# A change to a kernel

A Trainium2 kernel in Tile. Each change is traced through the code before it is run; then its result is given, and at the end why.

## The inputs

From the reference program:

~~~python
kernel_name = 'mk_decoder_preln_d2_seqx_r8_1fea44'
~~~

The reference program's inputs, by name, type and shape:

~~~text
x: float32 [4, 256, 256]
ctx_1024: float32 [4, 256, 128]
L0_attn_Wq: float32 [256, 256]
L0_attn_Wk: float32 [64, 256]
L0_attn_Wv: float32 [64, 256]
L0_attn_Wo: float32 [256, 256]
L0_xattn_in_proj_w: float32 [256, 128]
L0_xattn_conv_w: float32 [256, 1, 4]
L0_xattn_conv_b: float32 [256]
L0_xattn_x_proj_w: float32 [40, 256]
L0_xattn_dt_proj_w: float32 [256, 8]
L0_xattn_dt_proj_b: float32 [256]
L0_xattn_A_log: float32 [256, 16]
L0_xattn_D: float32 [256]
L0_ffn_gate_w: float32 [704, 256]
L0_ffn_up_w: float32 [704, 256]
L0_ffn_down_w: float32 [256, 704]
L0_ffn_gate_s: float32 [704]
L0_ffn_up_s: float32 [704]
L0_ffn_down_s: float32 [256]
L1_attn_w_qkv: float32 [3072, 256]
L1_attn_w_o: float32 [256, 2048]
L1_attn_qn_g: float32 [128]
L1_attn_qn_b: float32 [128]
L1_attn_kn_g: float32 [128]
L1_attn_kn_b: float32 [128]
L1_xattn_in_proj_w: float32 [256, 128]
L1_xattn_conv_w: float32 [256, 4]
L1_xattn_conv_b: float32 [256]
L1_xattn_x_proj_w: float32 [40, 256]
L1_xattn_dt_proj_w: float32 [256, 8]
L1_xattn_dt_proj_b: float32 [256]
L1_xattn_A_log: float32 [256, 16]
L1_xattn_D: float32 [256]
L1_ffn_Wr: float32 [32, 256]
L1_ffn_br: float32 [32]
L1_ffn_W1: float32 [32, 128, 256]
L1_ffn_W2: float32 [32, 256, 128]
L1_ffn_Ws1: float32 [256, 256]
L1_ffn_Ws2: float32 [256, 256]
~~~

## The kernel

This version passes the check below. Parts that the changes do not touch are left out, as marked.

~~~python
import math
from contextlib import ExitStack
import concourse.bass as bass
import concourse.tile as tile
from concourse import mybir
from concourse.masks import make_identity
from concourse._compat import with_exitstack
F32 = mybir.dt.float32
AF = mybir.ActivationFunctionType
ALU = mybir.AluOpType
AX = mybir.AxisListType
P = 128
B, S, HID = 4, 256, 256
NT = B * S // P
TOK = B * S
M_CONVW, M_CONVB, M_DTB, M_D, M_ALOG, M_COLS = 0, 8, 10, 12, 14, 46
P_GATES, P_UPS, P_COLS = 2 * M_COLS, 2 * M_COLS + 6, 2 * M_COLS + 12
R_DOWNS, R_BR, R_QG, R_QB, R_KG, R_KB, R_COLS = 0, 256, 288, 416, 544, 672, 800
C_COS0, C_SIN0, C_MASK0, C_COS1, C_SIN1, C_MASK1, C_COLS = 0, 64, 128, 512, 768, 1024, 1408
INTER = 704
NIC = 6
NH1, NKV1, D1 = 16, 4, 128
NE, EM = 32, 128
NEG = -1.0e30
SOFTCAP = 30.0
E_LOW = math.exp(-SOFTCAP)
@with_exitstack
def decoder_kernel(
    ctx: ExitStack,
    tc: tile.TileContext,
# ... lines 31 to 54 left out
):
    nc = tc.nc
    mm = nc.tensor.matmul
    cpool = ctx.enter_context(tc.tile_pool(name="cpool", bufs=1))
    small = ctx.enter_context(tc.tile_pool(name="small", bufs=4))
    work = ctx.enter_context(tc.tile_pool(name="work", bufs=2))
    psum = []
    def ps():
        return psum[-1].tile([P, 512], F32, tag="ps", name="ps")
    x = cpool.tile([P, NT, HID], F32, name="x")
    x_tok = x_in.rearrange("(t p) d -> p t d", p=P)
    cst = cpool.tile([P, C_COLS], F32, name="cst")
    par = cpool.tile([P, P_COLS], F32, name="par")
    row = cpool.tile([P, R_COLS], F32, name="row")
    ctxT = cpool.tile([P, TOK], F32, name="ctxT")
    wqkv1 = cpool.tile([P, 2, 3072], F32, name="wqkv1")
    mw = []
    for l in range(2):
        mw.append(
            (
                cpool.tile([P, 256], F32, name=f"inproj{l}"),
                cpool.tile([P, 2, 40], F32, name=f"xproj{l}"),
                cpool.tile([8, 256], F32, name=f"dtproj{l}"),
            )
        )
    ident = cpool.tile([P, P], F32, name="ident")
    make_identity(nc, ident)
    nhalf = cpool.tile([P, 24], F32, name="nhalf")
    nc.gpsimd.memset(nhalf, -0.5)
    dpool = ctx.enter_context(tc.tile_pool(name="dpool", bufs=1, space=bass.MemoryType.DRAM))
# ... lines 85 to 90 left out
        for dst, s in zip(mw[l], src):
            nc.scalar.dma_start(out=dst, in_=s)
    nc.scalar.dma_start(out=row, in_=rows.to_broadcast([P, R_COLS]))
    def ln_stats(srcs):
        n = len(srcs)
        mv = small.tile([P, n, 2], F32, tag="ln_mv", name="ln_mv")
        for i, s in enumerate(srcs):
            st = small.tile([P, 6], F32, tag="ln_st", name="ln_st")
            nc.vector.bn_stats(st, s)
            nc.vector.bn_aggr(mv[:, i, :], st)
        rs = small.tile([P, n], F32, tag="ln_rs", name="ln_rs")
        nc.vector.tensor_scalar(rs, mv[:, :, 1], 1e-5, None, ALU.add)
        nc.gpsimd.tensor_tensor(rs, rs, nhalf[:, 0:n], ALU.pow)
        return mv, rs
    def ln_transposed(b, dst):
        mv, rs = ln_stats([x[:, 2 * b + c, :] for c in range(2)])
        pt = ps()
        for c in range(2):
            xn = work.tile([P, HID], F32, tag="xn", name="xn")
            nc.vector.tensor_scalar(
                xn, x[:, 2 * b + c, :], mv[:, c, 0:1], rs[:, c : c + 1], ALU.subtract, ALU.mult
            )
            for f in range(2):
                nc.tensor.transpose(
                    pt[:, f * 256 + c * P : f * 256 + (c + 1) * P], xn[:, f * P : (f + 1) * P], ident
                )
        nc.scalar.copy(dst, pt.rearrange("p (f t) -> p f t", f=2))
    front = ctx.enter_context(tc.tile_pool(name="front", bufs=1))
    scan = ctx.enter_context(tc.tile_pool(name="scan", bufs=3))
    y_of = {}
    def tmp(name):
        return front.tile([P, 2 * (S + 3)], F32, tag="tmp", name=name, bufs=4)
    def mamba_front(l, bp):
        inproj, xproj, dtproj = mw[l]
        o = l * M_COLS
        cols = slice(bp * 512, (bp + 1) * 512)
        u = front.tile([P, 2, 512], F32, tag="u", name="u")
        dt = front.tile([P, 2, 512], F32, tag="dt", name="dt", bufs=2)
        du = front.tile([P, 2, 512], F32, tag="du", name="du", bufs=2)
        y = front.tile([P, 2, 512], F32, tag="y", name="y", bufs=2)
        xdbl = front.tile([40, 512], F32, tag="xdbl", name="xdbl")
        negA = front.tile([P, 32], F32, tag="negA", name="negA", bufs=2)
        bc = dpool.tile([32, 512], F32, name=f"bc{l}{bp}")
        for c in range(2):
            xp = tmp("xp").rearrange("p (b t) -> p b t", b=2)
            nc.gpsimd.memset(xp[:, :, 0:3], 0.0)
            pi = ps()
            mm(pi, lhsT=inproj[:, c * P : (c + 1) * P], rhs=ctxT[:, cols], start=True, stop=True)
            nc.scalar.copy(xp[:, :, 3 : S + 3], pi.rearrange("p (b t) -> p b t", b=2))
            cv = tmp("cv")[:, 0:512].rearrange("p (b t) -> p b t", b=2)
            w = o + M_CONVW + 4 * c
# ... lines 142 to 152 left out
        px = ps()
        for c in range(2):
            mm(px[0:40, :], lhsT=xproj[:, c, :], rhs=u[:, c, :], start=(c == 0), stop=(c == 1))
        nc.scalar.copy(xdbl, px[0:40, :])
        nc.sync.dma_start(out=bc, in_=xdbl[8:40, :])
        nc.scalar.activation(negA, par[:, o + M_ALOG : o + M_ALOG + 32], AF.Exp)
        nc.vector.tensor_scalar(negA, negA, 1e-25, -1.0, ALU.max, ALU.mult)
        parts = []
        for c in range(2):
            bias = par[:, o + M_DTB + c : o + M_DTB + c + 1]
            pd = ps()
            mm(pd, lhsT=dtproj[:, c * P : (c + 1) * P], rhs=xdbl[0:8, :], start=True, stop=True)
            e, e1 = tmp("sp_e")[:, 0:512], tmp("sp_e1")[:, 0:512]
            nc.scalar.activation(e, pd, AF.Abs, bias=bias)
            nc.scalar.activation(dt[:, c, :], pd, AF.Relu, bias=bias)
            nc.scalar.activation(e, e, AF.Exp, scale=-1.0)
            nc.vector.tensor_scalar(e1, e, 1.0, None, ALU.add)
            parts.append((c, e, e1))
        for c, e, e1 in parts:
# ... lines 172 to 180 left out
            )
        y_of[l, bp] = y
        return dt, du, y, negA, bc
    def mamba_scan(parts, psd):
        dt, du, y, negA, bc = parts
        for n in range(16):
            bt = scan.tile([P, 512], F32, tag="bt", name="bt")
            ct = scan.tile([P, 512], F32, tag="ct", name="ct")
            for dst, r in ((bt, n), (ct, 16 + n)):
                nc.sync.dma_start(out=dst, in_=bc[r : r + 1, :].to_broadcast([P, 512]))
            for c in range(2):
                a = c * 16 + n
                h = psd.tile([P, 512], F32, tag="h", name="h")
                nc.scalar.activation(h, dt[:, c, :], AF.Exp, scale=negA[:, a : a + 1])
                db = scan.tile([P, 512], F32, tag="db", name="db")
                nc.gpsimd.tensor_mul(db, bt, du[:, c, :])
                nc.vector.tensor_tensor_scan(h, h, db, 0.0, ALU.mult, ALU.add)
                hc = scan.tile([P, 512], F32, tag="hc", name="hc", bufs=2)
                nc.vector.tensor_mul(hc, h, ct)
                nc.gpsimd.tensor_add(y[:, c, :], y[:, c, :], hc)
            yield
    def run(gen, steps=99):
        for _ in range(steps):
            if next(gen, "end") == "end":
                break
    def mamba_gate(l, b):
        mv, rs = ln_stats([x[:, 2 * b + c, :] for c in range(2)])
        nb = small.tile([P, 2], F32, tag="g_nb", name="g_nb")
        nc.vector.scalar_tensor_tensor(nb, mv[:, :, 0], -1.0, rs, ALU.mult, ALU.mult)
        pt = ps()
        for c in range(2):
            sz = work.tile([P, S], F32, tag="sz", name="sz")
            nc.scalar.activation(
                sz, x[:, 2 * b + c, :], AF.Silu, bias=nb[:, c : c + 1], scale=rs[:, c : c + 1]
            )
            yg = work.tile([P, S], F32, tag="yg", name="yg")
            nc.gpsimd.tensor_mul(yg, y_of[l, b // 2][:, c, (b % 2) * S : (b % 2 + 1) * S], sz)
            for lh in range(2):
                nc.tensor.transpose(
                    pt[:, lh * 256 + c * P : lh * 256 + (c + 1) * P],
                    yg[:, lh * P : (lh + 1) * P],
                    ident,
                )
        xb = x[:, 2 * b : 2 * b + 2, :]
        nc.vector.tensor_add(xb, xb, pt.rearrange("p (t d) -> p t d", t=2))
    stage_a = ctx.enter_context(ExitStack())
    psum_a = [
        stage_a.enter_context(tc.tile_pool(name=n, bufs=k, space=bass.MemoryType.PSUM))
        for n, k in (("psp", 5), ("psd", 3))
    ]
    psum.append(psum_a[0])
    with ExitStack() as ph:
        wp = ph.enter_context(tc.tile_pool(name="a0w", bufs=1))
        ap = ph.enter_context(tc.tile_pool(name="a0", bufs=2))
        wqkv0 = wp.tile([P, 2, 384], F32, name="wqkv0")
        nc.sync.dma_start(out=wqkv0, in_=wqkv0_in)
        wo0 = wp.tile([P, 2, HID], F32, name="wo0")
        nc.sync.dma_start(out=wo0, in_=wo0_in)
        e_low = wp.tile([P, P], F32, name="e_low")
        nc.gpsimd.memset(e_low, E_LOW)
        far = wp.tile([P, 384], F32, name="far")
        nc.vector.tensor_scalar(far, cst[:, C_MASK0 : C_MASK0 + 384], 1.0, 500.0, ALU.subtract, ALU.mult)
        def attention0(b):
            xnT = work.tile([P, 2, S], F32, tag="xnT", name="xnT")
            ln_transposed(b, xnT)
            r = ap.tile([P, 2, 12, 32], F32, tag="r", name="r")
            rr = ap.tile([P, 2, 10, 32], F32, tag="rr", name="rr")
            for c in range(2):
                pq = ps()
                for f in range(2):
                    mm(
                        pq[:, 0:384],
                        lhsT=xnT[:, f, c * P : (c + 1) * P],
                        rhs=wqkv0[:, f, :],
# ... lines 255 to 271 left out
            mean = small.tile([P, 24], F32, tag="a0_mean", name="a0_mean")
# ... lines 273 to 276 left out
            sq = ap.tile([P, 24, 32], F32, tag="sq", name="sq")
            nc.scalar.activation(sq, rf, AF.Square)
            rs = small.tile([P, 2, 12], F32, tag="a0_rs", name="a0_rs")
# ... lines 280 to 283 left out
            qn = ap.tile([P, 2, 8, 32], F32, tag="qn", name="qn")
            krep = ap.tile([P, 2, 2, 4, 32], F32, tag="krep", name="krep")
            vn = ap.tile([P, 2, 2, 33], F32, tag="vn", name="vn")
# ... lines 287 to 293 left out
            qkT = ap.tile([P, 4, S], F32, tag="qkT", name="qkT")
            for c in range(2):
                nc.vector.tensor_mul(
                    krep[:, c],
                    r[:, c, 8:10, :].unsqueeze(2).to_broadcast([P, 2, 4, 32]),
                    rs[:, c, 8:10].unsqueeze(2).unsqueeze(3).to_broadcast([P, 2, 4, 32]),
                )
                pt = ps()
                for g in range(2):
                    nc.tensor.transpose(
                        pt[:, g * P : (g + 1) * P],
                        qn[:, c, 4 * g : 4 * g + 4, :].rearrange("p h d -> p (h d)"),
                        ident,
# ... lines 307 to 315 left out
            at = ap.tile([P, 2, 8, 32], F32, tag="at", name="at")
            for g in range(2):
                pr = ap.tile([P, 4, 384], F32, tag="pr", name="pr")
                for j in range(4):
                    hp = slice(32 * j, 32 * j + 32)
                    psc = ps()
                    mm(psc[:, 0:384], lhsT=ident, rhs=far, start=True, stop=False)
                    mm(psc[:, 0:256], lhsT=qkT[hp, 2 + g, 0:P], rhs=qkT[hp, g, :], start=False, stop=False)
                    mm(
                        psc[:, 256:384],
                        lhsT=qkT[hp, 2 + g, P:256],
# ... lines 327 to 330 left out
                    nc.scalar.activation(
                        pr[:, j, :], psc[:, 0:384], AF.Tanh, scale=256.0 / (math.sqrt(32.0) * SOFTCAP)
                    )
                nc.scalar.activation(pr, pr, AF.Exp, scale=SOFTCAP)
                po = ps()
                po4 = po[:, 0:264].rearrange("p (c j d) -> p c j d", c=2, j=4)
                mm(
                    po4[:, 0],
                    lhsT=e_low,
# ... lines 340 to 348 left out
                rden = small.tile([P, 2, 4], F32, tag="rden", name="rden")
                nc.vector.reciprocal(rden, po4[:, :, :, 32])
                nc.vector.tensor_mul(
                    at[:, :, 4 * g : 4 * g + 4, :],
                    po4[:, :, :, 0:32],
                    rden.unsqueeze(3).to_broadcast([P, 2, 4, 32]),
                )
            attnT = ap.tile([P, 2, S], F32, tag="attnT", name="attnT")
            pt = ps()
            for g in range(2):
                for c in range(2):
                    k = 2 * g + c
                    nc.tensor.transpose(
                        pt[:, k * P : (k + 1) * P],
                        at[:, c, 4 * g : 4 * g + 4, :].rearrange("p h d -> p (h d)"),
                        ident,
                    )
            nc.scalar.copy(attnT, pt.rearrange("p (g t) -> p g t", g=2))
            pout = ps()
            for c in range(2):
                for g in range(2):
                    mm(
                        pout[:, c * 256 : (c + 1) * 256],
                        lhsT=attnT[:, g, c * P : (c + 1) * P],
# ... lines 373 to 376 left out
            xb = x[:, 2 * b : 2 * b + 2, :]
            nc.vector.tensor_add(xb, xb, pout.rearrange("p (t d) -> p t d", t=2))
        s00 = mamba_scan(mamba_front(0, 0), psum_a[1])
        attention0(0)
        attention0(1)
        s01 = mamba_scan(mamba_front(0, 1), psum_a[1])
        attention0(2)
        attention0(3)
        run(s00)
    nc.sync.dma_start(out=wqkv1, in_=wqkv1_in)
    wh = wqkv1[:, :, 0 : 20 * D1].rearrange("p f (h d) -> p f h d", d=D1)
    wmean = cpool.tile([P, 2, 20], F32, name="wmean")
# ... lines 389 to 392 left out
    with ExitStack() as ph:
        wp = ph.enter_context(tc.tile_pool(name="f0w", bufs=1))
        fp = ph.enter_context(tc.tile_pool(name="f0", bufs=2))
        gw = wp.tile([P, 2, INTER], F32, name="gw")
        nc.sync.dma_start(out=gw, in_=gate_in)
        uw = wp.tile([P, 2, INTER], F32, name="uw")
        nc.sync.dma_start(out=uw, in_=up_in)
        dw = wp.tile([P, NIC, HID], F32, name="dw")
        nc.sync.dma_start(out=dw, in_=down_in)
        for hf in range(2):
            if hf == 1:
                run(s01)
            xnT = wp.tile([P, 2, 512], F32, tag="f_xnT", name="f_xnT")
            for bb in range(2):
                mamba_gate(0, 2 * hf + bb)
                ln_transposed(2 * hf + bb, xnT[:, :, bb * S : (bb + 1) * S])
            hT = wp.tile([P, NIC, 512], F32, tag="hT", name="hT")
            for ic in range(NIC):
                m = min(P, INTER - ic * P)
                pg, pu = ps(), ps()
                for dst, w in ((pg, gw), (pu, uw)):
                    for f in range(2):
                        mm(
                            dst[0:m, :],
                            lhsT=w[:, f, ic * P : ic * P + m],
# ... lines 418 to 421 left out
                sg = fp.tile([P, 512], F32, tag="sg", name="sg")
# ... lines 423 to 425 left out
                nc.vector.scalar_tensor_tensor(
# ... lines 427 to 430 left out
                    ALU.mult,
                    ALU.mult,
                )
            for t in range(4):
                pd = ps()
                for ic in range(NIC):
                    m = min(P, INTER - ic * P)
                    mm(
                        pd[:, 0:HID],
                        lhsT=hT[0:m, ic, t * P : (t + 1) * P],
# ... lines 441 to 444 left out
                dn = fp.tile([P, HID], F32, tag="dn", name="dn")
                nc.vector.tensor_mul(dn, pd[:, 0:HID], row[:, R_DOWNS : R_DOWNS + HID])
                nc.gpsimd.tensor_add(x[:, 4 * hf + t, :], x[:, 4 * hf + t, :], dn)
    scans = [mamba_front(1, bp) for bp in range(2)]
    psum.pop()
    stage_a.close()
    with ExitStack() as ph:
        wp = ph.enter_context(tc.tile_pool(name="a1w", bufs=1))
        ap = ph.enter_context(tc.tile_pool(name="a1", bufs=2))
        ps_q, ps_g, psd = [
            ph.enter_context(tc.tile_pool(name=n, bufs=k, space=bass.MemoryType.PSUM))
            for n, k in (("ps_q", 2), ("ps_g", 4), ("psd1", 2))
        ]
        psum.append(ps_g)
        scans = [mamba_scan(p, psd) for p in scans]
        wo1 = wp.tile([P, NH1, HID], F32, name="wo1")
        nc.sync.dma_start(out=wo1, in_=wo1_in)
        tabs = []
        for gcol, bcol in ((R_QG, R_QB), (R_KG, R_KB)):
            g_ = row[:, gcol : gcol + D1]
            b_ = row[:, bcol : bcol + D1]
            cg = wp.tile([P, 2, D1], F32, name=f"cg{gcol}")
            sg = wp.tile([P, 2, D1], F32, name=f"sg{gcol}")
            bt = wp.tile([P, 2, D1], F32, name=f"bt{gcol}")
            bs = wp.tile([P, 2, D1], F32, name=f"bs{gcol}")
# ... lines 470 to 484 left out
        btT = wp.tile([P, S], F32, name="btT")
        ptb = ps()
        for c in range(2):
            nc.tensor.transpose(ptb[:, c * P : (c + 1) * P], tabs[0][2][:, c, :], ident)
        nc.vector.tensor_scalar(btT, ptb[:, 0:S], qks, None, ALU.mult)
        def rsqrt(ss, scale):
            v = small.tile([P, 2, 4], F32, tag="rq", name="rq")
            nc.vector.tensor_scalar(v, ss, 1.0 / D1 / scale**2, 1e-5 / scale**2, ALU.mult, ALU.add)
            nc.gpsimd.tensor_tensor(v, v, nhalf[:, 0:8].rearrange("p (c h) -> p c h", c=2), ALU.pow)
            return v
        def project(xnT, c, ch):
            pq = ps_q.tile([P, 512], F32, tag="pq", name="pq")
            for f in range(2):
                mm(
                    pq,
                    lhsT=xnT[:, f, c * P : (c + 1) * P],
                    rhs=wqkv1[:, f, ch * 512 : (ch + 1) * 512],
                    start=(f == 0),
                    stop=(f == 1),
                )
            return pq
        def rotate(xnT, c, ch, ss):
            cg, sg, _ = tabs[ch == 4]
            pq = project(xnT, c, ch)
            sq = ap.tile([P, 512], F32, tag="sq", name="sq", bufs=1)
            nc.scalar.activation(sq, pq, AF.Square)
            qr = ap.tile([P, 4, D1], F32, tag="qr", name="qr", bufs=2)
            qs = ap.tile([P, 4, D1], F32, tag="qs", name="qs", bufs=1)
            nc.vector.tensor_mul(
                qr,
                pq.rearrange("p (h d) -> p h d", h=4),
                cg[:, c, :].unsqueeze(1).to_broadcast([P, 4, D1]),
            )
            nc.vector.tensor_mul(
                qs.rearrange("p h (two d) -> p h two d", two=2),
                pq.rearrange("p (h two d) -> p h two d", h=4, two=2)[:, :, ::-1, :],
                sg[:, c, :].rearrange("p (two d) -> p two d", two=2).unsqueeze(1).to_broadcast([P, 4, 2, 64]),
            )
            nc.vector.tensor_reduce(ss, sq.rearrange("p (h d) -> p h d", h=4), AX.X, ALU.add)
            nc.vector.tensor_add(qr, qr, qs)
            return qr
        def transposed(qr, c, dst):
            pt = ps()
            for i in range(4):
                nc.tensor.transpose(pt[:, i * P : (i + 1) * P], qr[:, i, :], ident)
            nc.scalar.copy(dst[:, :, c * P : (c + 1) * P], pt.rearrange("p (h t) -> p h t", h=4))
        def queries(xnT, g, qT):
            ss = small.tile([P, 2, 4], F32, tag="qss", name="qss")
            for c in range(2):
                transposed(rotate(xnT, c, g, ss[:, c, :]), c, qT)
            return rsqrt(ss, qks)
        def keys_values(b):
            xnT = work.tile([P, 2, S], F32, tag="xnT", name="xnT")
            ln_transposed(b, xnT)
            kT = ap.tile([P, NKV1, S], F32, tag="kT", name="kT")
            ss = small.tile([P, 2, 4], F32, tag="qss", name="qss")
            krs = [rotate(xnT, c, 4, ss[:, c, :]) for c in range(2)]
            rk = rsqrt(ss, 1.0)
            for c in range(2):
                for i in range(4):
                    nc.vector.scalar_tensor_tensor(
                        krs[c][:, i, :], krs[c][:, i, :], rk[:, c, i : i + 1], tabs[1][2][:, c, :],
                        ALU.mult, ALU.add,
                    )
                transposed(krs[c], c, kT)
            e = ap.tile([P, NKV1, 384], F32, tag="e", name="e", bufs=1)
            pe = ps()
            mm(pe, lhsT=btT[:, 0:P], rhs=kT[:, :, 0:P], start=True, stop=True)
            nc.vector.tensor_add(
                e[:, :, 0:P],
                pe.rearrange("p (g k) -> p g k", g=4),
                mask1[:, 0:P].unsqueeze(1).to_broadcast([P, 4, P]),
            )
            for gp in range(2):
                pe = ps()
                mm(pe, lhsT=btT[:, P:256], rhs=kT[:, 2 * gp : 2 * gp + 2, :], start=True, stop=True)
                nc.vector.tensor_add(
                    e[:, 2 * gp : 2 * gp + 2, P:384],
                    pe.rearrange("p (g k) -> p g k", g=2),
                    mask1[:, P:384].unsqueeze(1).to_broadcast([P, 2, 256]),
                )
            return xnT, kT, e
        def values(xnT):
            vt = ap.tile([P, 2, NKV1 * D1], F32, tag="vt", name="vt", bufs=1)
            for c in range(2):
                nc.scalar.copy(vt[:, c, :], project(xnT, c, 5))
            return vt
        def scores(qT, rq, kT, e):
            sc = ap.tile([P, 4, 384], F32, tag="sc", name="sc")
            p0 = ps()
            for j in range(4):
                mm(p0[:, j * P : (j + 1) * P], lhsT=qT[:, j, 0:P], rhs=kT[:, 0:P], start=True, stop=True)
            for j in range(4):
                nc.vector.scalar_tensor_tensor(
                    sc[:, j, 0:P], p0[:, j * P : (j + 1) * P], rq[:, 0, j : j + 1], e[:, 0:P],
                    ALU.mult, ALU.add,
                )
            for jp in range(2):
                p1 = ps()
                for j in range(2):
                    mm(
                        p1[:, j * 256 : (j + 1) * 256],
                        lhsT=qT[:, 2 * jp + j, P:256],
                        rhs=kT,
                        start=True,
                        stop=True,
                    )
                for j in range(2):
                    h = 2 * jp + j
                    nc.vector.scalar_tensor_tensor(
                        sc[:, h, P:384], p1[:, j * 256 : (j + 1) * 256], rq[:, 1, h : h + 1], e[:, P:384],
                        ALU.mult, ALU.add,
                    )
            nm = small.tile([P, 2, 4], F32, tag="nm", name="nm")
            nc.vector.tensor_reduce(nm[:, 0, :], sc[:, :, 0:P], AX.X, ALU.max, negate=True)
            nc.vector.tensor_reduce(nm[:, 1, :], sc[:, :, P:384], AX.X, ALU.max, negate=True)
            rsum = small.tile([P, 2, 4], F32, tag="rsum", name="rsum")
            for j in range(4):
                for qc, part in ((0, sc[:, j, 0:P]), (1, sc[:, j, P:384])):
                    nc.scalar.activation(
                        part, part, AF.Exp, bias=nm[:, qc, j : j + 1], accum_out=rsum[:, qc, j : j + 1]
                    )
            nc.vector.reciprocal(rsum, rsum)
            for qc, part, w in ((0, sc[:, :, 0:P], P), (1, sc[:, :, P:384], 256)):
                nc.gpsimd.tensor_mul(part, part, rsum[:, qc, :].unsqueeze(2).to_broadcast([P, 4, w]))
            return sc
        def weighted(sc, vt, g, oT):
            vcols = slice(g * D1, (g + 1) * D1)
            pTb = ap.tile([P, 4, P], F32, tag="pTb", name="pTb", bufs=1)
            pt = ps()
            for j in range(4):
                nc.tensor.transpose(pt[:, j * P : (j + 1) * P], sc[:, j, 256:384], ident)
            nc.scalar.copy(pTb.rearrange("p j q -> p (j q)"), pt)
            for jp in range(2):
                pTa = ap.tile([P, 2, 2, P], F32, tag="pTa", name="pTa")
                pt = ps()
                for j in range(2):
                    for qc in range(2):
                        k = 2 * j + qc
                        nc.tensor.transpose(
                            pt[:, k * P : (k + 1) * P], sc[:, 2 * jp + j, qc * P : (qc + 1) * P], ident
                        )
                nc.scalar.copy(pTa.rearrange("p j c q -> p (j c q)"), pt)
                po = ps()
                mm(po, lhsT=vt[:, 0, vcols], rhs=pTa.rearrange("p j c q -> p (j c q)"), start=True, stop=False)
                mm(
                    po.rearrange("p (j c q) -> p j c q", j=2, c=2)[:, :, 1, :],
                    lhsT=vt[:, 1, vcols],
                    rhs=pTb[:, 2 * jp : 2 * jp + 2, :],
                    start=False,
                    stop=True,
                )
                nc.scalar.copy(oT[:, 2 * jp : 2 * jp + 2, :], po.rearrange("p (j q) -> p j q", j=2))
        def project_out(b, gp, oTs):
            pout = ps()
            for c in range(2):
                for h in range(8):
                    mm(
                        pout[:, c * 256 : (c + 1) * 256],
                        lhsT=oTs[h // 4][:, h % 4, c * P : (c + 1) * P],
                        rhs=wo1[:, 8 * gp + h, :],
                        start=(h == 0),
                        stop=(h == 7),
                    )
            xb = x[:, 2 * b : 2 * b + 2, :]
            nc.vector.tensor_add(xb, xb, pout.rearrange("p (t d) -> p t d", t=2))
        queued, scored, oTs, vts = [], [], [], []
        def finish():
            b, g, sc, xnT = scored.pop(0)
            if g == 0:
                vts[:] = [values(xnT)]
            vt = vts[0]
            oTs.append(ap.tile([P, 4, S], F32, tag="oT", name="oT", bufs=2))
            weighted(sc, vt, g, oTs[-1])
            if g % 2 == 1:
                project_out(b, g // 2, oTs)
                oTs.clear()
            if b % 2 == 1 and g == NKV1 - 1:
                run(scans[b // 2])
                mamba_gate(1, b - 1)
                mamba_gate(1, b)
        def score():
            b, g, qT, rq, kT, xnT, e = queued.pop(0)
            scored.append((b, g, scores(qT, rq, kT[:, g, :], e[:, g, :]), xnT))
        for b in range(B):
            xnT, kT, e = keys_values(b)
            for g in range(NKV1):
                qT = ap.tile([P, 4, S], F32, tag="qT", name="qT", bufs=2)
                rq = queries(xnT, g, qT)
                queued.append((b, g, qT, rq, kT, xnT, e))
                if len(queued) > 1:
                    score()
                if len(scored) > 1:
                    finish()
                run(scans[b // 2], 2)
        score()
        while scored:
            finish()
        psum.pop()
    with ExitStack() as ph:
        ew = ph.enter_context(tc.tile_pool(name="ew", bufs=2))
        wp = ph.enter_context(tc.tile_pool(name="moew", bufs=1))
        tp = ph.enter_context(tc.tile_pool(name="moet", bufs=4))
        ps_h = ph.enter_context(tc.tile_pool(name="ps_h", bufs=3, space=bass.MemoryType.PSUM))
        ps_e = ph.enter_context(tc.tile_pool(name="ps_e", bufs=5, space=bass.MemoryType.PSUM))
        psum.append(ps_e)
        EG = 4
        def expert_weights(eg):
            w1 = ew.tile([P, EG, 2, EM], F32, tag="w1", name="w1")
            nc.sync.dma_start(out=w1, in_=w1_in[:, eg * EG : (eg + 1) * EG])
            w2 = ew.tile([P, EG, HID], F32, tag="w2", name="w2")
            nc.sync.dma_start(out=w2, in_=w2_in[:, eg * EG : (eg + 1) * EG])
            return w1, w2
        wr = wp.tile([P, 2, NE], F32, name="wr")
        nc.sync.dma_start(out=wr, in_=wr_in)
        ws1 = wp.tile([P, 2, 2, EM], F32, name="ws1")
        nc.sync.dma_start(out=ws1, in_=ws1_in)
        ws2 = wp.tile([P, 2, HID], F32, name="ws2")
        nc.sync.dma_start(out=ws2, in_=ws2_in)
        xnT = wp.tile([P, 2, TOK], F32, name="moe_xnT")
        acc = wp.tile([P, NT, HID], F32, name="acc")
        gate = wp.tile([P, NT, NE], F32, name="gate")
        sig = wp.tile([P, NT, NE], F32, name="sig")
        for b in range(B):
            ln_transposed(b, xnT[:, :, b * S : (b + 1) * S])
        pr = ps()
# ... lines 711 to 727 left out
        hi = wp.tile([P, 3, NT * 8], F32, name="hi")
        lo = wp.tile([P, 3, NT * 8], F32, name="lo")
# ... lines 730 to 736 left out
        gsel = wp.tile([P, NT, 12], F32, name="gsel")
# ... lines 738 to 743 left out
        esel = wp.tile([P, NT, NE + 2], F32, name="esel")
        nc.vector.memset(esel, 8.0)
        top = wp.tile([P, NT, 8], F32, name="top")
        gm = wp.tile([P, NT, 12], F32, name="gm")
# ... lines 748 to 757 left out
        etop = wp.tile([P, NT, 8], F32, name="etop")
        em = wp.tile([P, NT, NE + 2], F32, name="em")
# ... lines 760 to 765 left out
        gs = wp.tile([P, NT], F32, name="gs")
# ... lines 767 to 771 left out
        def hidden(w1, hf):
            ph_ = ps_h.tile([P, 512], F32, tag="ph", name="ph")
            for f in range(2):
                mm(
                    ph_,
                    lhsT=w1[:, f, :],
                    rhs=xnT[:, f, hf * 512 : (hf + 1) * 512],
                    start=(f == 0),
                    stop=(f == 1),
                )
            hr = tp.tile([P, 512], F32, tag="hr", name="hr")
            nc.scalar.activation(hr, ph_, AF.Relu)
            hT = tp.tile([P, 512], F32, tag="hT1", name="hT1")
            nc.gpsimd.tensor_mul(hT, hr, hr)
            return hT
        for hf in range(2):
            hs = [hidden(ws1[:, j], hf) for j in range(2)]
            for t2 in range(2):
                po = ps()
# ... lines 791 to 803 left out
        def experts_out(e, w2, hf, hT):
            for t2 in range(2):
                po = ps()
                for t in range(2):
                    tl = 2 * t2 + t
                    mm(
                        po[:, t * 256 : (t + 1) * 256],
                        lhsT=hT[:, tl * P : (tl + 1) * P],
                        rhs=w2,
                        start=True,
                        stop=True,
                    )
                for t in range(2):
                    tl = 4 * hf + 2 * t2 + t
                    nc.vector.scalar_tensor_tensor(
                        acc[:, tl, :],
                        po[:, t * 256 : (t + 1) * 256],
                        gate[:, tl, e : e + 1],
                        acc[:, tl, :],
                        ALU.mult,
                        ALU.add,
                    )
        waiting = []
        for eg in range(NE // EG):
            w1, w2 = expert_weights(eg)
            for i in range(EG):
                for hf in range(2):
                    waiting.append((eg * EG + i, w2[:, i, :], hf, hidden(w1[:, i], hf)))
                    if len(waiting) > 2:
                        experts_out(*waiting.pop(0))
        for step in waiting:
            experts_out(*step)
        out_tok = out.rearrange("(t p) d -> p t d", p=P)
        for b in range(B):
            tl = slice(2 * b, 2 * b + 2)
            nc.gpsimd.tensor_add(acc[:, tl, :], acc[:, tl, :], x[:, tl, :])
            nc.sync.dma_start(out=out_tok[:, tl, :], in_=acc[:, tl, :])
def _constants():
    import numpy as np
    f32 = np.float32
# ... lines 844 to 862 left out
def kernel(**inputs):
# ... lines 864 to 867 left out
    f32 = np.float32
    def chunks(w):
        k, n = w.shape
        return w.reshape(k // P, P, n).transpose(1, 0, 2)
    def percol(v):
        return chunks(v.reshape(v.shape[0], -1)).reshape(P, -1)
    def pad768(v):
        o = np.zeros((NIC * P,) + v.shape[1:], f32)
        o[: v.shape[0]] = v
        return o
# ... lines 878 to 925 left out
    args = [
        nc.dram_tensor(n, v.shape, mybir.dt.from_np(v.dtype), kind="ExternalInput").ap()
        for n, v in arrays.items()
    ]
    args.append(nc.dram_tensor("out_dram", (TOK, HID), F32, kind="ExternalOutput").ap())
# ... lines 931 to 935 left out
~~~

## The check

Each version is built for the chip and then run in the instruction-level simulator with its race detector on. The run must end, and the outputs must be finite and agree with the reference within bounds. A version can fail by a data race, a semaphore race, a deadlock, NaN or inf, wrong values, a read of memory that it has not written, or a refusal by the build. The simulator fills memory that was never written with NaN and refuses most reads of bytes that still belong to an earlier tile. Tile gives a tile its slot at its first write; tiles of one tag take their slots in the order in which the code first writes them, while other ready work may be reordered; a deadlock over slots is found when the kernel is built.

## Change 1, to the kernel above

~~~diff
--- before.py
+++ after.py
@@ -58,9 +58,13 @@
     cpool = ctx.enter_context(tc.tile_pool(name="cpool", bufs=1))
     small = ctx.enter_context(tc.tile_pool(name="small", bufs=4))
     work = ctx.enter_context(tc.tile_pool(name="work", bufs=2))
-    psum = []
-    def ps():
-        return psum[-1].tile([P, 512], F32, tag="ps", name="ps")
+    def ps(pool):
+        return pool.tile([P, 512], F32, tag="ps", name="ps")
+    def psum_pools(stack, **bufs):
+        return [
+            stack.enter_context(tc.tile_pool(name=n, bufs=k, space=bass.MemoryType.PSUM))
+            for n, k in bufs.items()
+        ]
     x = cpool.tile([P, NT, HID], F32, name="x")
     x_tok = x_in.rearrange("(t p) d -> p t d", p=P)
     cst = cpool.tile([P, C_COLS], F32, name="cst")
@@ -102,9 +106,9 @@
         nc.vector.tensor_scalar(rs, mv[:, :, 1], 1e-5, None, ALU.add)
         nc.gpsimd.tensor_tensor(rs, rs, nhalf[:, 0:n], ALU.pow)
         return mv, rs
-    def ln_transposed(b, dst):
+    def ln_transposed(b, dst, pool):
         mv, rs = ln_stats([x[:, 2 * b + c, :] for c in range(2)])
-        pt = ps()
+        pt = ps(pool)
         for c in range(2):
             xn = work.tile([P, HID], F32, tag="xn", name="xn")
             nc.vector.tensor_scalar(
@@ -120,7 +124,7 @@
     y_of = {}
     def tmp(name):
         return front.tile([P, 2 * (S + 3)], F32, tag="tmp", name=name, bufs=4)
-    def mamba_front(l, bp):
+    def mamba_front(l, bp, pool):
         inproj, xproj, dtproj = mw[l]
         o = l * M_COLS
         cols = slice(bp * 512, (bp + 1) * 512)
@@ -134,7 +138,7 @@
         for c in range(2):
             xp = tmp("xp").rearrange("p (b t) -> p b t", b=2)
             nc.gpsimd.memset(xp[:, :, 0:3], 0.0)
-            pi = ps()
+            pi = ps(pool)
             mm(pi, lhsT=inproj[:, c * P : (c + 1) * P], rhs=ctxT[:, cols], start=True, stop=True)
             nc.scalar.copy(xp[:, :, 3 : S + 3], pi.rearrange("p (b t) -> p b t", b=2))
             cv = tmp("cv")[:, 0:512].rearrange("p (b t) -> p b t", b=2)
@@ -150,7 +154,7 @@
                 AF.Silu,
                 bias=par[:, o + M_CONVB + c : o + M_CONVB + c + 1],
             )
-        px = ps()
+        px = ps(pool)
         for c in range(2):
             mm(px[0:40, :], lhsT=xproj[:, c, :], rhs=u[:, c, :], start=(c == 0), stop=(c == 1))
         nc.scalar.copy(xdbl, px[0:40, :])
@@ -160,7 +164,7 @@
         parts = []
         for c in range(2):
             bias = par[:, o + M_DTB + c : o + M_DTB + c + 1]
-            pd = ps()
+            pd = ps(pool)
             mm(pd, lhsT=dtproj[:, c * P : (c + 1) * P], rhs=xdbl[0:8, :], start=True, stop=True)
             e, e1 = tmp("sp_e")[:, 0:512], tmp("sp_e1")[:, 0:512]
             nc.scalar.activation(e, pd, AF.Abs, bias=bias)
@@ -181,33 +185,46 @@
             )
         y_of[l, bp] = y
         return dt, du, y, negA, bc
-    def mamba_scan(parts, psd):
+    def mamba_scan(parts, psd, psy=None):
         dt, du, y, negA, bc = parts
-        for n in range(16):
-            bt = scan.tile([P, 512], F32, tag="bt", name="bt")
-            ct = scan.tile([P, 512], F32, tag="ct", name="ct")
-            for dst, r in ((bt, n), (ct, 16 + n)):
-                nc.sync.dma_start(out=dst, in_=bc[r : r + 1, :].to_broadcast([P, 512]))
-            for c in range(2):
-                a = c * 16 + n
-                h = psd.tile([P, 512], F32, tag="h", name="h")
-                nc.scalar.activation(h, dt[:, c, :], AF.Exp, scale=negA[:, a : a + 1])
-                db = scan.tile([P, 512], F32, tag="db", name="db")
-                nc.gpsimd.tensor_mul(db, bt, du[:, c, :])
-                nc.vector.tensor_tensor_scan(h, h, db, 0.0, ALU.mult, ALU.add)
-                hc = scan.tile([P, 512], F32, tag="hc", name="hc", bufs=2)
-                nc.vector.tensor_mul(hc, h, ct)
-                nc.gpsimd.tensor_add(y[:, c, :], y[:, c, :], hc)
-            yield
+        def row_of(r, name):
+            t_ = scan.tile([P, 512], F32, tag=name, name=name)
+            nc.sync.dma_start(out=t_, in_=bc[r : r + 1, :].to_broadcast([P, 512]))
+            return t_
+        def state(n, c, bt, ct):
+            a = c * 16 + n
+            h = psd.tile([P, 512], F32, tag="h", name="h")
+            nc.scalar.activation(h, dt[:, c, :], AF.Exp, scale=negA[:, a : a + 1])
+            db = scan.tile([P, 512], F32, tag="db", name="db")
+            nc.gpsimd.tensor_mul(db, bt, du[:, c, :])
+            nc.vector.tensor_tensor_scan(h, h, db, 0.0, ALU.mult, ALU.add)
+            hc = scan.tile([P, 512], F32, tag="hc", name="hc", bufs=2)
+            nc.vector.tensor_mul(hc, h, ct)
+            return hc
+        if psy is None:
+            for n in range(16):
+                bt, ct = row_of(n, "bt"), row_of(16 + n, "ct")
+                for c in range(2):
+                    nc.gpsimd.tensor_add(y[:, c, :], y[:, c, :], state(n, c, bt, ct))
+                yield
+            return
+        for c in range(2):
+            yp = ps(psy)
+            for n in range(16):
+                hc = state(n, c, row_of(n, "bt"), row_of(16 + n, "ct"))
+                mm(yp, lhsT=ident, rhs=hc, start=(n == 0), stop=(n == 15))
+                if n % 2 == 1:
+                    yield
+            nc.vector.tensor_add(y[:, c, :], y[:, c, :], yp)
     def run(gen, steps=99):
         for _ in range(steps):
             if next(gen, "end") == "end":
                 break
-    def mamba_gate(l, b):
+    def mamba_gate(l, b, pool):
         mv, rs = ln_stats([x[:, 2 * b + c, :] for c in range(2)])
         nb = small.tile([P, 2], F32, tag="g_nb", name="g_nb")
         nc.vector.scalar_tensor_tensor(nb, mv[:, :, 0], -1.0, rs, ALU.mult, ALU.mult)
-        pt = ps()
+        pt = ps(pool)
         for c in range(2):
             sz = work.tile([P, S], F32, tag="sz", name="sz")
             nc.scalar.activation(
@@ -224,11 +241,7 @@
         xb = x[:, 2 * b : 2 * b + 2, :]
         nc.vector.tensor_add(xb, xb, pt.rearrange("p (t d) -> p t d", t=2))
     stage_a = ctx.enter_context(ExitStack())
-    psum_a = [
-        stage_a.enter_context(tc.tile_pool(name=n, bufs=k, space=bass.MemoryType.PSUM))
-        for n, k in (("psp", 5), ("psd", 3))
-    ]
-    psum.append(psum_a[0])
+    pa, pb, pc, psd, psy = psum_pools(stage_a, pa=2, pb=2, pc=1, psd=2, psy=1)
     with ExitStack() as ph:
         wp = ph.enter_context(tc.tile_pool(name="a0w", bufs=1))
         ap = ph.enter_context(tc.tile_pool(name="a0", bufs=2))
@@ -242,11 +255,11 @@
         nc.vector.tensor_scalar(far, cst[:, C_MASK0 : C_MASK0 + 384], 1.0, 500.0, ALU.subtract, ALU.mult)
         def attention0(b):
             xnT = work.tile([P, 2, S], F32, tag="xnT", name="xnT")
-            ln_transposed(b, xnT)
+            ln_transposed(b, xnT, pa)
             r = ap.tile([P, 2, 12, 32], F32, tag="r", name="r")
             rr = ap.tile([P, 2, 10, 32], F32, tag="rr", name="rr")
             for c in range(2):
-                pq = ps()
+                pq = ps(pa)
                 for f in range(2):
                     mm(
                         pq[:, 0:384],
@@ -298,7 +311,7 @@
                     r[:, c, 8:10, :].unsqueeze(2).to_broadcast([P, 2, 4, 32]),
                     rs[:, c, 8:10].unsqueeze(2).unsqueeze(3).to_broadcast([P, 2, 4, 32]),
                 )
-                pt = ps()
+                pt = ps(pa)
                 for g in range(2):
                     nc.tensor.transpose(
                         pt[:, g * P : (g + 1) * P],
@@ -318,7 +331,7 @@
                 pr = ap.tile([P, 4, 384], F32, tag="pr", name="pr")
                 for j in range(4):
                     hp = slice(32 * j, 32 * j + 32)
-                    psc = ps()
+                    psc = ps(pb)
                     mm(psc[:, 0:384], lhsT=ident, rhs=far, start=True, stop=False)
                     mm(psc[:, 0:256], lhsT=qkT[hp, 2 + g, 0:P], rhs=qkT[hp, g, :], start=False, stop=False)
                     mm(
@@ -332,7 +345,7 @@
                         pr[:, j, :], psc[:, 0:384], AF.Tanh, scale=256.0 / (math.sqrt(32.0) * SOFTCAP)
                     )
                 nc.scalar.activation(pr, pr, AF.Exp, scale=SOFTCAP)
-                po = ps()
+                po = ps(pc)
                 po4 = po[:, 0:264].rearrange("p (c j d) -> p c j d", c=2, j=4)
                 mm(
                     po4[:, 0],
@@ -354,7 +367,7 @@
                     rden.unsqueeze(3).to_broadcast([P, 2, 4, 32]),
                 )
             attnT = ap.tile([P, 2, S], F32, tag="attnT", name="attnT")
-            pt = ps()
+            pt = ps(pc)
             for g in range(2):
                 for c in range(2):
                     k = 2 * g + c
@@ -364,7 +377,7 @@
                         ident,
                     )
             nc.scalar.copy(attnT, pt.rearrange("p (g t) -> p g t", g=2))
-            pout = ps()
+            pout = ps(pc)
             for c in range(2):
                 for g in range(2):
                     mm(
@@ -376,13 +389,14 @@
                     )
             xb = x[:, 2 * b : 2 * b + 2, :]
             nc.vector.tensor_add(xb, xb, pout.rearrange("p (t d) -> p t d", t=2))
-        s00 = mamba_scan(mamba_front(0, 0), psum_a[1])
+        s00, s01 = [mamba_scan(mamba_front(0, bp, pa), psd, psy) for bp in range(2)]
         attention0(0)
+        run(s00, 4)
         attention0(1)
-        s01 = mamba_scan(mamba_front(0, 1), psum_a[1])
+        run(s00)
         attention0(2)
+        run(s01, 4)
         attention0(3)
-        run(s00)
     nc.sync.dma_start(out=wqkv1, in_=wqkv1_in)
     wh = wqkv1[:, :, 0 : 20 * D1].rearrange("p f (h d) -> p f h d", d=D1)
     wmean = cpool.tile([P, 2, 20], F32, name="wmean")
@@ -404,12 +418,12 @@
                 run(s01)
             xnT = wp.tile([P, 2, 512], F32, tag="f_xnT", name="f_xnT")
             for bb in range(2):
-                mamba_gate(0, 2 * hf + bb)
-                ln_transposed(2 * hf + bb, xnT[:, :, bb * S : (bb + 1) * S])
+                mamba_gate(0, 2 * hf + bb, pc)
+                ln_transposed(2 * hf + bb, xnT[:, :, bb * S : (bb + 1) * S], pc)
             hT = wp.tile([P, NIC, 512], F32, tag="hT", name="hT")
             for ic in range(NIC):
                 m = min(P, INTER - ic * P)
-                pg, pu = ps(), ps()
+                pg, pu = ps(pb), ps(pb)
                 for dst, w in ((pg, gw), (pu, uw)):
                     for f in range(2):
                         mm(
@@ -432,7 +446,7 @@
                     ALU.mult,
                 )
             for t in range(4):
-                pd = ps()
+                pd = ps(pa)
                 for ic in range(NIC):
                     m = min(P, INTER - ic * P)
                     mm(
@@ -445,17 +459,12 @@
                 dn = fp.tile([P, HID], F32, tag="dn", name="dn")
                 nc.vector.tensor_mul(dn, pd[:, 0:HID], row[:, R_DOWNS : R_DOWNS + HID])
                 nc.gpsimd.tensor_add(x[:, 4 * hf + t, :], x[:, 4 * hf + t, :], dn)
-    scans = [mamba_front(1, bp) for bp in range(2)]
-    psum.pop()
+    scans = [mamba_front(1, bp, pc) for bp in range(2)]
     stage_a.close()
     with ExitStack() as ph:
         wp = ph.enter_context(tc.tile_pool(name="a1w", bufs=1))
         ap = ph.enter_context(tc.tile_pool(name="a1", bufs=2))
-        ps_q, ps_g, psd = [
-            ph.enter_context(tc.tile_pool(name=n, bufs=k, space=bass.MemoryType.PSUM))
-            for n, k in (("ps_q", 2), ("ps_g", 4), ("psd1", 2))
-        ]
-        psum.append(ps_g)
+        ps_q, ps_s, ps_t, ps_o, psd = psum_pools(ph, ps_q=2, ps_s=1, ps_t=2, ps_o=1, psd1=2)
         scans = [mamba_scan(p, psd) for p in scans]
         wo1 = wp.tile([P, NH1, HID], F32, name="wo1")
         nc.sync.dma_start(out=wo1, in_=wo1_in)
@@ -483,7 +492,7 @@
         mask1 = cst[:, C_MASK1 : C_MASK1 + 384]
         qks = 1.0 / math.sqrt(D1)
         btT = wp.tile([P, S], F32, name="btT")
-        ptb = ps()
+        ptb = ps(ps_t)
         for c in range(2):
             nc.tensor.transpose(ptb[:, c * P : (c + 1) * P], tabs[0][2][:, c, :], ident)
         nc.vector.tensor_scalar(btT, ptb[:, 0:S], qks, None, ALU.mult)
@@ -493,7 +502,7 @@
             nc.gpsimd.tensor_tensor(v, v, nhalf[:, 0:8].rearrange("p (c h) -> p c h", c=2), ALU.pow)
             return v
         def project(xnT, c, ch):
-            pq = ps_q.tile([P, 512], F32, tag="pq", name="pq")
+            pq = ps(ps_q)
             for f in range(2):
                 mm(
                     pq,
@@ -524,7 +533,7 @@
             nc.vector.tensor_add(qr, qr, qs)
             return qr
         def transposed(qr, c, dst):
-            pt = ps()
+            pt = ps(ps_t)
             for i in range(4):
                 nc.tensor.transpose(pt[:, i * P : (i + 1) * P], qr[:, i, :], ident)
             nc.scalar.copy(dst[:, :, c * P : (c + 1) * P], pt.rearrange("p (h t) -> p h t", h=4))
@@ -535,7 +544,7 @@
             return rsqrt(ss, qks)
         def keys_values(b):
             xnT = work.tile([P, 2, S], F32, tag="xnT", name="xnT")
-            ln_transposed(b, xnT)
+            ln_transposed(b, xnT, ps_t)
             kT = ap.tile([P, NKV1, S], F32, tag="kT", name="kT")
             ss = small.tile([P, 2, 4], F32, tag="qss", name="qss")
             krs = [rotate(xnT, c, 4, ss[:, c, :]) for c in range(2)]
@@ -548,7 +557,7 @@
                     )
                 transposed(krs[c], c, kT)
             e = ap.tile([P, NKV1, 384], F32, tag="e", name="e", bufs=1)
-            pe = ps()
+            pe = ps(ps_s)
             mm(pe, lhsT=btT[:, 0:P], rhs=kT[:, :, 0:P], start=True, stop=True)
             nc.vector.tensor_add(
                 e[:, :, 0:P],
@@ -556,7 +565,7 @@
                 mask1[:, 0:P].unsqueeze(1).to_broadcast([P, 4, P]),
             )
             for gp in range(2):
-                pe = ps()
+                pe = ps(ps_s)
                 mm(pe, lhsT=btT[:, P:256], rhs=kT[:, 2 * gp : 2 * gp + 2, :], start=True, stop=True)
                 nc.vector.tensor_add(
                     e[:, 2 * gp : 2 * gp + 2, P:384],
@@ -571,7 +580,7 @@
             return vt
         def scores(qT, rq, kT, e):
             sc = ap.tile([P, 4, 384], F32, tag="sc", name="sc")
-            p0 = ps()
+            p0 = ps(ps_s)
             for j in range(4):
                 mm(p0[:, j * P : (j + 1) * P], lhsT=qT[:, j, 0:P], rhs=kT[:, 0:P], start=True, stop=True)
             for j in range(4):
@@ -580,7 +589,7 @@
                     ALU.mult, ALU.add,
                 )
             for jp in range(2):
-                p1 = ps()
+                p1 = ps(ps_s)
                 for j in range(2):
                     mm(
                         p1[:, j * 256 : (j + 1) * 256],
@@ -611,13 +620,13 @@
         def weighted(sc, vt, g, oT):
             vcols = slice(g * D1, (g + 1) * D1)
             pTb = ap.tile([P, 4, P], F32, tag="pTb", name="pTb", bufs=1)
-            pt = ps()
+            pt = ps(ps_t)
             for j in range(4):
                 nc.tensor.transpose(pt[:, j * P : (j + 1) * P], sc[:, j, 256:384], ident)
             nc.scalar.copy(pTb.rearrange("p j q -> p (j q)"), pt)
             for jp in range(2):
                 pTa = ap.tile([P, 2, 2, P], F32, tag="pTa", name="pTa")
-                pt = ps()
+                pt = ps(ps_t)
                 for j in range(2):
                     for qc in range(2):
                         k = 2 * j + qc
@@ -625,7 +634,7 @@
                             pt[:, k * P : (k + 1) * P], sc[:, 2 * jp + j, qc * P : (qc + 1) * P], ident
                         )
                 nc.scalar.copy(pTa.rearrange("p j c q -> p (j c q)"), pt)
-                po = ps()
+                po = ps(ps_o)
                 mm(po, lhsT=vt[:, 0, vcols], rhs=pTa.rearrange("p j c q -> p (j c q)"), start=True, stop=False)
                 mm(
                     po.rearrange("p (j c q) -> p j c q", j=2, c=2)[:, :, 1, :],
@@ -636,7 +645,7 @@
                 )
                 nc.scalar.copy(oT[:, 2 * jp : 2 * jp + 2, :], po.rearrange("p (j q) -> p j q", j=2))
         def project_out(b, gp, oTs):
-            pout = ps()
+            pout = ps(ps_o)
             for c in range(2):
                 for h in range(8):
                     mm(
@@ -661,8 +670,8 @@
                 oTs.clear()
             if b % 2 == 1 and g == NKV1 - 1:
                 run(scans[b // 2])
-                mamba_gate(1, b - 1)
-                mamba_gate(1, b)
+                mamba_gate(1, b - 1, ps_t)
+                mamba_gate(1, b, ps_t)
         def score():
             b, g, qT, rq, kT, xnT, e = queued.pop(0)
             scored.append((b, g, scores(qT, rq, kT[:, g, :], e[:, g, :]), xnT))
@@ -680,14 +689,12 @@
         score()
         while scored:
             finish()
-        psum.pop()
     with ExitStack() as ph:
         ew = ph.enter_context(tc.tile_pool(name="ew", bufs=2))
         wp = ph.enter_context(tc.tile_pool(name="moew", bufs=1))
         tp = ph.enter_context(tc.tile_pool(name="moet", bufs=4))
         ps_h = ph.enter_context(tc.tile_pool(name="ps_h", bufs=3, space=bass.MemoryType.PSUM))
         ps_e = ph.enter_context(tc.tile_pool(name="ps_e", bufs=5, space=bass.MemoryType.PSUM))
-        psum.append(ps_e)
         EG = 4
         def expert_weights(eg):
             w1 = ew.tile([P, EG, 2, EM], F32, tag="w1", name="w1")
@@ -706,8 +713,8 @@
         gate = wp.tile([P, NT, NE], F32, name="gate")
         sig = wp.tile([P, NT, NE], F32, name="sig")
         for b in range(B):
-            ln_transposed(b, xnT[:, :, b * S : (b + 1) * S])
-        pr = ps()
+            ln_transposed(b, xnT[:, :, b * S : (b + 1) * S], ps_e)
+        pr = ps(ps_e)
         for t in range(NT):
             for f in range(2):
                 mm(
@@ -787,7 +794,7 @@
         for hf in range(2):
             hs = [hidden(ws1[:, j], hf) for j in range(2)]
             for t2 in range(2):
-                po = ps()
+                po = ps(ps_e)
                 for t in range(2):
                     for j in range(2):
                         mm(
@@ -803,7 +810,7 @@
                 )
         def experts_out(e, w2, hf, hT):
             for t2 in range(2):
-                po = ps()
+                po = ps(ps_e)
                 for t in range(2):
                     tl = 2 * t2 + t
                     mm(
~~~

### Trace

1. Hunks, in order.
   - `ps()` becomes `ps(pool)`; `psum_pools(stack, **bufs)` is new; the `psum` list goes.
   - `ln_transposed`, `mamba_front` and `mamba_gate` take a `pool`.
   - `mamba_scan` gains `psy`, with helpers `row_of` and `state`. With `psy` it runs c outermost and sums `hc` in a PSUM tile `yp`.
   - Stage A pools become pa=2, pb=2, pc=1, psd=2, psy=1, in place of 5+3.
   - `attention0` uses pa, pb and pc. Both layer-0 fronts are now issued before `attention0(0)`, and the `run` calls move.
   - Feed-forward: gate and LN use pc, `pg`/`pu` use pb, `pd` uses pa; the layer-1 fronts use pc.
   - Attention 1: ps_q=2, ps_s=1, ps_t=2, ps_o=1, psd1=2. The MoE names `ps_e`.

2. Banks. One [P,512] fp32 tile is 2048 bytes, one bank. Stage A: 2+2+1+2+1 = 8. Attention 1: 2+1+2+1+2 = 8. MoE: 3+5 = 8. `stage_a.close()` precedes the attention 1 pools, so all three stages fit the 8 banks per partition. SBUF tags and `bufs` counts do not change.

3. Names. Does any call still use the old `ps()` or `psum`? Every printed call, from `pt` in `ln_transposed` to `po` in `experts_out`, has a replacement, and each append and pop of `psum` is deleted. `psum_a[1]` was read only in the two replaced `mamba_scan` lines. `psd` is rebound in attention 1, but `state` closes over the parameter of its own `mamba_scan` call, so s00 and s01 keep the stage A pool. Parts of attention0, mamba_front, kernel and _constants are left out, and nothing is assumed of them.

4. Accumulation in `yp`. `mm(yp, lhsT=ident, rhs=hc, start=(n == 0), stop=(n == 15))`: K=128, M=128, N=512, and ident.T @ hc = hc. Trip n=0 starts, overwriting; n=1 to 14 add; n=15 adds and stops. The group stays open over yields, with attention matmuls between. Could another `start=True` clear its written bits? The Trainium skill's PSUM page says that a first matmul clears the bits of its own 2 KiB bank on the quadrants it writes, and only that bank. `yp` is the sole tile of psy, and psc, po, pq and h live in other banks. No other group can enter this one.

5. Result in y. `nc.vector.tensor_add(y[:, c, :], y[:, c, :], yp)` has one PSUM input and one SBUF input with an SBUF output. The PSUM page allows a VectorE instruction one PSUM tensor input, so this is legal. The former code added each hc into y; now y gains the sum of the same sixteen in another fp32 order. No term is lost or doubled: `a = c * 16 + n` still covers 0 to 31, and rows n and 16+n are loaded once for each c. The TensorE read of `hc` is tracked like any other access, so its two slots rotate after the matmul has read them.

6. Running the generator. There are 8 yields for each c, 16 in all. `run(s00, 4)` issues n=0..7 of c=0. `run(s00)` then resumes at n=8, ends c=0 with its add, does c=1 and its add after the sixteenth yield, and reaches "end" within 99 steps. s01 gets 4 steps before `attention0(3)`, then `run(s01)` at hf==1. Is any y read early? `mamba_gate(0, 0)` and `(0, 1)` come at hf=0, after s00 has ended; gates 2 and 3 come after `run(s01)`. Each gate therefore sees the complete sum.

7. The single psy slot. If s01 wrote its `yp` while s00 still owned one, the build could find a cycle. Within one generator the c=0 `yp` is last read by the add emitted before the c=1 start. The order of emission therefore never needs two slots.

8. Early second front. Before s00 starts, both parts are live: dt, du, y and negA have `bufs=2`, so slots 0 and 1 are taken. u and xdbl have one slot each: front(0,1) first writes u after the uses of front(0,0), as the scan receives only `dt, du, y, negA, bc`. The third dt, in front(1,0), needs s00 done, and the third y needs gates 0 and 1; both are emitted earlier. The fourth needs s01 and gates 2 and 3, earlier too. tmp's four slots hold e and e1 of two c, consumed in the `parts` loop before the next front's `xp`. `bc00` and `bc01` are separate DRAM tiles, each written before its scan loads rows of it.

9. pc with one slot. In attention0 `po` of g=0 ends at `tensor_mul` before g=1 writes; then `pt` ends at the copy to attnT, then `pout` at the x add. In the feed-forward, gate's `pt` is read by the add to x before LN's `pt` is written. In front(1, bp), `pi` ends at its copy, `px` at the xdbl copy, `pd` at Abs and Relu, each before the next. None overlaps in emission order.

10. pa and pb with two slots. `pg, pu` are both live and fill pb exactly; their readers are partly left out, but psc and the pairs are used within their own trip on the printed lines. `pd` in pa is read by `tensor_mul(dn, ...)` at once. The LN `pt`, `pq` and transposed `pt` of attention0 rotate in pa; their copies are partly unseen.

11. Attention 1 pools. ps_s: each `pe` is read by its add before the next; p0 takes four matmuls, then four vector reads, then p1 of jp=0 and of jp=1, each fully read. ps_o: `po` ends at the copy to oT, after which comes `po` or `pout`. ps_t: every `pt` ends at its copy or add. `project` keeps two slots under tag "ps". Since first writes within a tag follow emission order, and each tile's last reader precedes its successor by `bufs`, the earliest pending instruction can always go; reordering of ready work does not close a cycle.

12. The psy=None branch. Arguments are evaluated first, so `state` emits the products before the gpsimd add to y. bt and ct are loaded once for each n and there is one yield per n, 16 in all. The schedule of `run(scans[b // 2], 2)` over 8 groups, followed by the full run, stays correct.

13. Weighing. No fault follows from the printed lines. The riskiest new access is the open `yp` group across yields, with one slot for s00 and s01 to share; `run(s00)` before `attention0(2)` and a bank owned only by `yp` close it. The remaining doubt is in left-out readers of the shrunken pools. The forecast is that the version passes.

Verdict before the run: it passes the check (chance of passing: 90 in 100).

### Result

The version deadlocked.

~~~text
DeadlockException: Deadlock detected!
Tile e_2913 (needed by I-2916, InstTensorTensor from kernel.py::562) is waiting for a slot of tag 'e' (without tag= or offset=, a tile's tag is its name) of pool 'a1' (bufs=1); all of that tag's slots are held by e_2327.
Tile ps_2917 (needed by I-2918, InstMatmult from kernel.py::569) is waiting for a slot of tag 'ps' (without tag= or offset=, a tile's tag is its name) of pool 'ps_s' (bufs=1); all of that tag's slots are held by ps_2914.
Tile qT_3067 (needed by I-3085, InstTensorCopy from kernel.py::539) is waiting for a slot of tag 'qT' (without tag= or offset=, a tile's tag is its name) of pool 'a1' (bufs=2); all of that tag's slots are held by qT_2683, qT_2923.
Tile vt_3303 (needed by I-3307, InstTensorCopy from kernel.py::579) is waiting for a slot of tag 'vt' (without tag= or offset=, a tile's tag is its name) of pool 'a1' (bufs=1); all of that tag's slots are held by vt_2604.
Tile ps_3384 (needed by I-3385, InstMatmult from kernel.py::507) is waiting for a slot of tag 'ps' (without tag= or offset=, a tile's tag is its name) of pool 'ps_q' (bufs=2); all of that tag's slots are held by ps_3304, ps_3308.
If the tiles on a line above must be live at the same time, raise bufs= for their tag or give some of them another tag.
  line 938, in kernel: with tile.TileContext(nc) as tc:
~~~

## Trying a fix

`e_2913`, for batch 1, waits for the single `e` slot of `e_2327`. Its last reader, `scores` of (0, 3), is emitted only after `keys_values(1)` and `queries` of (1, 0). The first `pe`, `ps_2914`, holds the one `ps_s` slot until its add can write `e_2913`; the second, `ps_2917`, waits for it, and `p0` of (0, 3) stands behind both. That closes a cycle. Formerly three blocked `pe` left a fourth `ps_g` slot for rotation; `ps_s=1` removed it. The `qT`, `vt` and `ps_q` lines follow from the stalled scores. The old `e` must be readable without passing `pe`, so both `pe` sites go to `ps_t`: two slots in `ps_s` would not pass three `pe`, and `e` with `bufs=2` costs 6144 more bytes per partition.

~~~diff
--- before.py
+++ after.py
@@ -558,5 +558,5 @@
                 transposed(krs[c], c, kT)
             e = ap.tile([P, NKV1, 384], F32, tag="e", name="e", bufs=1)
-            pe = ps(ps_s)
+            pe = ps(ps_t)
             mm(pe, lhsT=btT[:, 0:P], rhs=kT[:, :, 0:P], start=True, stop=True)
             nc.vector.tensor_add(
@@ -566,5 +566,5 @@
             )
             for gp in range(2):
-                pe = ps(ps_s)
+                pe = ps(ps_t)
                 mm(pe, lhsT=btT[:, P:256], rhs=kT[:, 2 * gp : 2 * gp + 2, :], start=True, stop=True)
                 nc.vector.tensor_add(
~~~

`ps_s` now serves only `scores`. For (0, 3) its `qT` transposes and the release of its `sc` slot by `finish` of (0, 1) are emitted before `keys_values(1)`, so blocked `pe` tiles in `ps_t` cannot hold it up. It then frees `e_2327`. The same order holds at later batches. Banks remain eight and SBUF is unchanged. The risk is a fault in a stage that the stopped build had not reached. Chance of passing: 92 in 100.

The patched version passed the check.

The run confirms that moving both `pe` sites to `ps_t` breaks the circle; neither hunk was run alone, and the patched version was not run on a chip. The patch cures the fault for the check. It gives up the split between `pe` and the transposes: two blocked `pe` fill `ps_t`, and those of `queries` for (1, 0) queue behind the third. Computing `e` after the previous batch's last `scores` is another place to mend.

## Why change 1 failed

The rule, stated with the check, is that a tile takes its slot at its first write and that first writes of one tag keep code order. A tile blocked at the head of a tag therefore blocks all later tiles of that tag, even the one whose use would free it. Before the change `e` had `bufs=1` too; the four banks of `ps_g` protected it, since three `pe` could wait while the fourth served the transposes and `p0`.

On a chip. The build stops while the instructions are being ordered, so no program exists and nothing reaches a chip.

On a chip. The build stops while the instructions are being ordered, so no program exists and nothing reaches a chip.

The trace in hindsight. Step 11 went wrong. It wrote "each `pe` is read by its add before the next" and then "each tile's last reader precedes its successor by `bufs`". The second sentence was never tested on `e`, the tile that the add writes. The line `if len(queued) > 1: score()` leaves the last group of a batch for after the next batch's first `queries`, so the read `e[:, g, :]` comes after the successor's first write. Running the loop to b=1 would have shown it.

Step 2's remark that SBUF tags and `bufs` counts do not change was true, yet nobody then asked which one-slot SBUF tiles had leaned on the spare banks. The emission-order argument of steps 7 and 9 holds on the printed lines; in step 11 its premise was false for `e`, and so was its conclusion that "the earliest pending instruction can always go". Step 13 carried the error on: "No fault follows from the printed lines" is false, since the circle lies wholly in printed lines, and the remaining doubt was not only in left-out readers. The patched version leaves the late read of `e` as it is and only takes `pe` out of the queue in which `p0` stands.

To carry over. When a change splits a shared PSUM pool into smaller ones, look for tiles whose slot is needed again by a first write emitted before the old tile's last reader, as with the one-slot `e` in a loop that scores one step late, and check whether any tile which that reader depends on must queue behind the blocked ones.
